# A change to a kernel

A Trainium2 kernel in raw Bass. Each change is traced through the code before it is run; then its result is given, and at the end why.

## The inputs

From the reference program:

~~~python
kernel_name = 'mk_adaln_d1_jaxref_r8_e971c3'
~~~

The reference program's inputs, by name, type and shape:

~~~text
L0_attn_x: float32 [1, 2048, 256]
L0_attn_w_qa: float32 [256, 96]
L0_attn_q_a_norm_w: float32 [96]
L0_attn_w_qb: float32 [96, 3072]
L0_attn_w_kva: float32 [256, 128]
L0_attn_kv_a_norm_w: float32 [64]
L0_attn_w_kvb: float32 [64, 4096]
L0_attn_w_o: float32 [2048, 256]
L0_ffn_w_gate: float32 [256, 8]
L0_ffn_wi_0: float32 [8, 256, 128]
L0_ffn_wi_1: float32 [8, 256, 128]
L0_ffn_wo: float32 [8, 128, 256]
L0_c: float32 [1, 256]
L0_wmod: float32 [256, 1536]
~~~

## The kernel

This version passes the check below. Parts that the changes do not touch are left out, as marked.

~~~python
import math
from contextlib import ExitStack
import numpy as np
import concourse.bass as bass
import concourse.mybir as mybir
F32 = mybir.dt.float32
F32R = mybir.dt.float32r
BF16 = mybir.dt.bfloat16
F16 = mybir.dt.float16
U32 = mybir.dt.uint32
ACT = mybir.ActivationFunctionType
ALU = mybir.AluOpType
AXX = mybir.AxisListType.X
P = 128
S, D = 2048, 256
H, QL, KVL = 16, 96, 64
DN, DR, DV = 128, 64, 128
E, M = 8, 128
NT = S // P
NP = H // 2
KD = D // P
BT = 4
NB = NT // BT
BW = BT * P
SCALE = 1.0 / math.sqrt(DN + DR)
# ... lines 26 to 32 stand in the diff
for _k, (_i, _h) in enumerate(ITEMS):
    FIRST.append(len(CHUNKS))
    for _c in range(_i // 4 + 1):
# ... lines 36 to 74 stand in the diff
    def sb(scope, name, shape, dt=F32):
        return scope.enter_context(nc.sbuf_tensor(name, shape, dt))
    def sem(name):
        return stack.enter_context(nc.semaphore(name))
    with stack:
# ... lines 80 to 86 stand in the diff
        neg_half = sb(stack, "neg_half", [P, 2 * BT])
        turnstile = sb(stack, "turnstile", [P, 1])
        attn = ExitStack()
        kt_a_hi = sb(attn, "kt_a_hi", [P, S], F32R)
        kt_a_lo = sb(attn, "kt_a_lo", [P, S], F32R)
        kt_b_hi = sb(attn, "kt_b_hi", [P, S], F32R)
        kt_b_lo = sb(attn, "kt_b_lo", [P, S], F32R)
        ql_hi = sb(attn, "ql_hi", [QL, S], F32R)
        ql_lo = sb(attn, "ql_lo", [QL, S], F32R)
        values = sb(attn, "values", [P, NT, 2 * KVL], F16)
        cos2 = sb(attn, "cos2", [P, S])
        sin2 = sb(attn, "sin2", [P, S])
        ident16 = sb(attn, "ident16", [P, P], BF16)
        mask16 = sb(attn, "mask16", [P, P], BF16)
        wq_dram = nc.dram_tensor("wq_parts", (2, NP + 1, QL, 3 * P), F32, kind="Internal").ap()
# ... lines 102 to 105 left out
def prepare(nc, sb, sem, k):
    bank, lat, ident, modc, gates, neg_half = k["bank"], k["lat"], k["ident"], k["modc"], k["gates"], k["neg_half"]
    turnstile = k["turnstile"]
    w_vo, wq_dram, values, ident16, mask16 = k["w_vo"], k["wq_dram"], k["values"], k["ident16"], k["mask16"]
    kt = [(k["kt_a_hi"], k["kt_a_lo"]), (k["kt_b_hi"], k["kt_b_lo"]), (k["ql_hi"], k["ql_lo"])]
    with ExitStack() as own:
        flat = lat[:, :, :].rearrange("p t n -> p (t n)")
        ends = np.cumsum([0, H * (DN + DR), H * (DN + DV), H * D, KD * 6 * D, NT * DR, NT * DR]).tolist()
        wqb, wkvb, wov, wm, ck, sk = (flat[:, a:b] for a, b in zip(ends[:-1], ends[1:]))
        wqb = wqb[0:QL].rearrange("p (h n) -> p h n", h=H)
        wkvb = wkvb[0:KVL].rearrange("p (h n) -> p h n", h=H)
        wov = wov.rearrange("p (h n) -> p h n", h=H)
        wm = wm.rearrange("p (k n) -> p k n", k=KD)
        ck = ck.rearrange("p (t n) -> p t n", t=NT)
        sk = sk.rearrange("p (t n) -> p t n", t=NT)
        xs = sb(own, "xs", [P, NT, D])
        wa = sb(own, "wa", [P, KD, QL + KVL + DR])
        qnw = sb(own, "qnw", [QL, 1])
        kvnw = sb(own, "kvnw", [KVL, 1])
        wqb_t = sb(own, "wqb_t", [P, H, QL])
        wk_t = sb(own, "wk_t", [P, H, KVL])
        wv_t = sb(own, "wv_t", [P, H, KVL])
# ... lines 128 to 135 left out
        junk = sb(own, "junk", [P, BT, QL + KVL])
# ... lines 137 to 144 left out
        n_kk = BT * (2 * KVL + DR)
        kk = gate_place[:, 0:n_kk].rearrange("p (t n) -> p t n", t=BT)
        krot = gate_place[:, n_kk:n_kk + BT * DR].rearrange("p (t n) -> p t n", t=BT)
# ... lines 148 to 157 left out
        def group_out(kind, g):
# ... lines 159 to 161 left out
            to = wk_t if kind == "k" else wv_t
            return to[:, 8 * g:8 * g + 8, :], bank[n][:, :].rearrange("p (h n) -> p h n", h=8)
        even, odd = (wqb.rearrange("p (g two) n -> p g two n", two=2)[:, :, :, DN:].rearrange(
            "p g two (i e) -> p g two i e", e=2)[:, :, :, :, e] for e in range(2))
        def pair_cols(w, at, e):
            return w[:, :, at:at + DR].rearrange("p g (i e) -> p g i e", e=2)[:, :, :, e]
        moves = []
        for at, hd in ((KVL, 0), (P, 1)):
            moves += [(at, 0, even[:, :, hd], 1.0), (at, 1, odd[:, :, hd], 1.0)]
        for at, hd in ((2 * P, 1), (2 * P + DR, 0)):
            moves += [(at, 0, odd[:, :, hd], -1.0), (at, 1, even[:, :, hd], 1.0)]
        def abs_view(w, g, hd):
            at = 0 if hd == 0 else P + DR
            return w[:, 4 * g:4 * g + 4, at:at + KVL], bank[g][0:QL, :].rearrange(
                "p (j two n) -> p j two n", two=2, n=KVL)[:, :, hd, :]
        with nc.Block() as block:
            @block.sync
            def _(sp):
                for kd in range(KD):
                    sp.dma_start(ccol[:, kd:kd + 1], k["c"][0, kd * P:kd * P + P].rearrange("(p a) -> p a", a=1)).then_inc(ld_mod, 16)
                sp.dma_start(wm, k["wmod"].rearrange("(k p) n -> p k n", p=P)).then_inc(ld_mod, 16)
                sp.dma_start(qnw[:, :], k["q_norm"].rearrange("(p a) -> p a", a=1)).then_inc(ld_qb, 16)
                sp.dma_start(wqb, k["w_qb"].rearrange("p (h n) -> p h n", h=H)).then_inc(ld_qb, 16)
                sp.dma_start(wa[:, :, 0:QL], k["w_qa"].rearrange("(k p) n -> p k n", p=P)).then_inc(ld_a, 16)
                sp.dma_start(wa[:, :, QL:], k["w_kva"].rearrange("(k p) n -> p k n", p=P)).then_inc(ld_a, 16)
                sp.dma_start(wov, k["w_o"].rearrange("(h p) n -> p h n", p=P)).then_inc(ld_o, 16)
                sp.wait_ge(wqh_ok, 4 + len(moves))
                sp.wait_ge(wql_ok, 4 + len(moves))
# ... lines 190 to 263 left out
            def _(dve):
# ... lines 265 to 310 left out
                with dve.Fori(0, NB) as b:
# ... lines 312 to 327 left out
                    for t in range(BT):
# ... lines 329 to 337 left out
                        to = krot[:, t, :].rearrange("p (i e) -> p i e", e=2)
                        for e in range(2):
                            dve.tensor_tensor(out=to[:, :, e], in0=swapped[:, :, 1 - e], in1=skt[:, :, e],
                                              op=ALU.mult).then_inc(kk_v, 1)
                    for n, (hi, lo) in enumerate(kt):
                        dve.wait_ge(hi_ok, b * 3 + n + 1)
                        rows = QL if n == 2 else P
                        at = bass.ds(b * BW, BW)
                        dve.tensor_tensor(out=lo[:, at], in0=bank[(6, 7, 0)[n]][0:rows, :], in1=hi[:, at].bitcast(F32),
                                          op=ALU.subtract).then_inc(lo_ok, 1)
            @block.tensor
            def _(pe):
                pe.wait_ge(ld_mod, 16 * (KD + 1))
                pe.wait_ge(silu_c, 1)
                for j, part in enumerate((0, 1, 3, 4)):
                    for kd in range(KD):
                        at = part * D + kd * P
                        for kk_ in range(KD):
                            last = pe.matmul(bank[0][:, j * KD + kd:j * KD + kd + 1], wm[:, kk_, at:at + P],
                                             csilu[:, kk_:kk_ + 1], start=(kk_ == 0), stop=(kk_ == KD - 1))
                last.then_inc(mod_mm, 1)
                pe.wait_ge(crep_ok, KD)
                for j, part in enumerate((2, 5)):
                    for kk_ in range(KD):
                        last = pe.matmul(bank[1][:, j * D:j * D + D], crep[:, kk_, :], wm[:, kk_, part * D:part * D + D],
                                         start=(kk_ == 0), stop=(kk_ == KD - 1))
                last.then_inc(mod_mm, 1)
# ... lines 365 to 368 left out
                for kind, g in groups:
                    n, step, rows, of = {"q": (g, 4, QL, wqb), "k": (4 + g, 8, KVL, wkvb), "v": (6 + g, 8, KVL, wkvb)}[kind]
                    at = DN if kind == "v" else 0
                    for j in range(step):
                        last = pe.transpose(bank[n][:, j * (BW // step):j * (BW // step) + rows],
                                            of[:, step * g + j, at:at + P], ident[0:rows, 0:rows])
                    last.then_inc(wt_mm, 1)
                pe.wait_ge(wt_a, 4)
                pe.wait_ge(wt_v, 4)
                for g in range(2):
                    for j in range(8):
                        last = pe.matmul(bank[g][0:QL, j * KVL:j * KVL + KVL], wqb_t[:, 8 * g + j, :], wk_t[:, 8 * g + j, :],
                                         start=True, stop=True)
                    last.then_inc(abs_mm, 1)
                pe.wait_ge(ld_o, 16)
                for n in range(NP // 2):
                    for j in range(4):
                        h = 4 * n + j
                        last = pe.matmul(bank[2 + n][(h % 2) * KVL:(h % 2) * KVL + KVL, (j // 2) * D:(j // 2) * D + D],
                                         wv_t[:, h, :], wov[:, h, :], start=True, stop=True)
                    last.then_inc(vo_mm, 1)
                pe.wait_ge(wql_ok, 4 + len(moves))
                pe.wait_ge(vo_ok, NP // 2)
                pe.wait_ge(ld_a, 32)
                with pe.Fori(0, NB) as b:
                    pe.wait_ge(xn_ok, b * BT + BT)
                    for kd in range(KD):
                        for t in range(BT):
                            last = pe.transpose(bank[kd][:, t * P:t * P + P], xn[:, t, kd * P:kd * P + P], ident[:, :])
                        last.then_inc(xt_mm, 1)
                    pe.wait_ge(ht_ok, b * KD + KD)
                    for t in range(BT):
                        for kd in range(KD):
                            last = pe.matmul(bank[2 + t][:, 0:QL + KVL + DR], ht[:, kd, t * P:t * P + P], wa[:, kd, :],
                                             start=(kd == 0), stop=(kd == KD - 1))
                        last.then_inc(a_mm, 1)
                    pe.wait_ge(kk_ok, b + 1)
                    for n, at in enumerate((0, KVL)):
                        for t in range(BT):
                            last = pe.transpose(bank[6 + n][:, t * P:t * P + P], kk[:, t, at:at + P], ident[:, :])
                        last.then_inc(kk_mm, 1)
                    for t in range(BT):
                        last = pe.transpose(bank[0][0:QL, t * P:t * P + P], qn[:, t, :], ident[:, :])
                    last.then_inc(kk_mm, 1)
def attend(nc, sb, sem, k):
    bank, lat, rowsum, ident, wq_dram, values = k["bank"], k["lat"], k["rowsum"], k["ident"], k["wq_dram"], k["values"]
    cos2, sin2, ident16, mask16 = k["cos2"], k["sin2"], k["ident16"], k["mask16"]
    kt_hi, kt_lo = (k["kt_a_hi"], k["kt_b_hi"]), (k["kt_a_lo"], k["kt_b_lo"])
    ql = (k["ql_hi"], k["ql_lo"])
    s_bank, t_bank, o_bank = bank[0:S_RING], bank[S_RING:S_RING + 2], bank[S_RING + 2]
    with ExitStack() as own:
        wq = [sb(own, f"wq_pair_{p}", [QL, 3 * P], F32R) for p in ("hi", "lo")]
        q_hi = sb(own, "q_hi", [P, 2, 2, BW], F32R)
        q_lo = sb(own, "q_lo", [P, 2, 2, BW], F32R)
        qf = sb(own, "qf", [P, 2, BW])
        qs = sb(own, "qs", [P, BW])
        probs = sb(own, "probs", [P, P_RING, BW])
        pt = sb(own, "pt", [P, PT_RING, BW])
        pt_lo = sb(own, "pt_lo", [P, PT_RING, BW], F16)
        mx = sb(own, "mx", [P, MX_RING, 4])
        nmx = sb(own, "nmx", [P, MX_RING])
        shift = sb(own, "shift", [P, MX_RING])
        wq_in = sem("wq_in")
        q_sum = sem("q_sum")
        q_hi_ok = sem("q_hi_ok")
        q_lo_ok = sem("q_lo_ok")
        sc_done = sem("sc_done")
        chunk_max = sem("chunk_max")
        row_max = sem("row_max")
        max_ok = sem("max_ok")
        exp_done = sem("exp_done")
        use_done = sem("use_done")
        bank_read = {e: sem(f"bank_read_{e}") for e in "av"}
        low_ok = {e: sem(f"low_ok_{e}") for e in "vp"}
        pv_done = sem("pv_done")
# ... lines 444 to 488 stand in the diff
                sp.wait_ge(wq_in, 32 * (NP + 1))
# ... lines 490 to 569 stand in the diff
                                dve.wait_ge(use_done, hp * NU + (BASE_USES + u + 1))
                                dve.wait_ge(pv_done, hp * NC + (CREDIT + s - PT_RING + 1))
                                dve.tensor_copy(full, bank_of(u)[:, 0:n * P]).then_inc(bank_read["v"], 1)
                            if low_on_vector(s):
# ... lines 574 to 591 stand in the diff
                pe.sem_inc(pv_done, CREDIT)
# ... lines 593 to 620 stand in the diff
                    wait_read(pe, hp, u - 2)
                    for j in range(n):
                        last = pe.transpose(bank_of(u)[:, j * P:j * P + P], probs[:, s % P_RING, j * P:j * P + P], ident[:, :])
                    last.then_inc(use_done, 1)
                def weigh(hp, s):
                    item, c, n = CHUNKS[s]
                    e = "v" if low_on_vector(s) else "p"
                    pe.wait_ge(low_ok[e], hp * LOWS[e] + lows(e, s + 1))
                    if s == FIRST[item]:
                        pe.wait_ge(sum_read, hp * NI + (item + 1))
                    for j in range(n):
                        key = 4 * c + j
                        high = cut(pt[:, s % PT_RING, j * P:j * P + P])
                        end = s == FIRST[item + 1] - 1 and j == n - 1
                        pe.matmul(o_bank[:, 0:2 * KVL], high, values[:, key, :], start=(c == 0 and j == 0), stop=False)
# ... lines 636 to 664 stand in the diff
    bank, lat, rowsum, ident, gates = k["bank"], k["lat"], k["rowsum"], k["ident"], k["gates"]
    modc, neg_half, w_vo, turnstile = k["modc"], k["neg_half"], k["w_vo"], k["turnstile"]
    with ExitStack() as own:
        xs = sb(own, "xs_again", [P, NT, D])
        wi = [sb(own, f"wi_{n}", [P, KD, E, M]) for n in range(2)]
        wo = sb(own, "wo_sb", [P, E, D])
        wg = sb(own, "wg", [P, KD, E])
        den = sb(own, "den", [P, BT, H])
        rden = sb(own, "rden", [P, BT, H])
        lat_n = sb(own, "lat_n", [P, 2, H, KVL])
        lat_t = sb(own, "lat_t", [P, 2, NP, P])
        y = sb(own, "y", [P, BT, D])
        stats = sb(own, "stats2", [P, BT, 6])
# ... lines 678 to 680 left out
        ht = sb(own, "ht2", [P, KD, BW])
# ... lines 682 to 694 left out
        silu = sb(own, "silu", [P, 2, BW])
        inner = sb(own, "inner", [P, 2, BW])
# ... lines 697 to 700 left out
        with nc.Block() as block:
            @block.sync
            def _(sp):
                sp.dma_start(xs[:, :, :], k["x"].rearrange("a (t p) d -> p (a t) d", p=P)).then_inc(q["x2_in"], 16)
                sp.dma_start(wg[:, :, :], k["w_gate"].rearrange("(k p) e -> p k e", p=P)).then_inc(q["wg_in"], 16)
                sp.dma_start(wo[:, :, :], k["wo"].rearrange("e p d -> p e d")).then_inc(q["wo_in"], 16)
                for n, w in enumerate(("wi_0", "wi_1")):
                    for kd in range(KD):
                        sp.dma_start(wi[n][:, kd], k[w].rearrange("e (k p) m -> k p e m", p=P)[kd]).then_inc(q["wi_in"], 16)
                rows = k["out"].rearrange("a (t p) d -> p (a t) d", p=P)
                with sp.Fori(0, NB) as b:
                    sp.wait_ge(q["down_read"], b * (BT * E) + BT * E)
                    sp.dma_start(rows[:, bass.ds(b * BT, BT), :], y[:, :, :]).then_inc(q["out_ok"], 16)
                sp.wait_ge(q["out_ok"], 16 * NB)
            @block.gpsimd
            def _(pool):
# ... lines 717 to 720 left out
                for e in range(E):
                    pool.tensor_tensor(out=wo[:, e, :], in0=wo[:, e, :], in1=gates[:, 1, :], op=ALU.mult).then_inc(q["wo_ok"], 1)
                with pool.Fori(0, NB) as b:
# ... lines 724 to 726 left out
            def _(act):
                with act.Fori(0, NB) as b:
                    for t in range(BT):
                        for half in range(2):
# ... lines 731 to 733 left out
                            act.activation(lat_t[:, t % 2, 4 * half:4 * half + 4, :],
                                           bank[half][:, :].rearrange("p (j n) -> p j n", n=P), ACT.Copy).then_inc(q["latt_ok"], 1)
                    for kd in range(KD):
                        act.wait_ge(q["xt2_mm"], b * KD + (kd + 1))
                        act.activation(ht[:, kd, :], bank[4 + kd][:, :], ACT.Identity, scale=modc[:, 3, kd:kd + 1],
                                       bias=modc[:, 2, kd:kd + 1]).then_inc(q["ht2_ok"], 1)
                    act.wait_ge(q["gap_ok"], b + 1)
                    act.activation(ratio[:, :], gap[:, :], ACT.Exp).then_inc(q["ratio_ok"], 1)
                    for e in range(E):
                        act.wait_ge(q["up_mm"], b * E + (e + 1))
                        if e >= 2:
                            act.wait_ge(q["inner_ok"], b * E + (e - 1))
                        act.activation(silu[:, e % 2, :], bank[(0, 6)[e % 2]][:, :], ACT.Silu).then_inc(q["silu_ok"], 1)
            @block.vector
            def _(dve):
# ... lines 749 to 755 stand in the diff
                    dve.wait_ge(q["rden_ok"], b + 1)
                    for t in range(BT):
                        if t >= 2:
                            dve.wait_ge(q["latt_mm"], b * 8 + (2 * t - 2))
                        dve.tensor_tensor(out=lat_n[:, t % 2], in0=lat[:, bass.ds(b * BT + t, 1), :].rearrange(
                            "p a (h n) -> p (a h) n", h=H), in1=rden[:, t, :].unsqueeze(2).to_broadcast([P, H, KVL]),
                            op=ALU.mult).then_inc(q["latn_ok"], 1)
                    with_x = xs[:, bass.ds(b * BT, BT), :]
                    for t in range(BT):
                        dve.wait_ge(q["att_mm"], b * BT + (t + 1))
                        dve.tensor_tensor(out=y[:, t, :], in0=bank[2 + t % 2][:, 0:D], in1=with_x[:, t, :],
                                          op=ALU.add).then_inc(q["y_ok"], 1)
# ... lines 768 to 775 left out
                    dve.tensor_scalar(rstd[:, :], mv[:, :, 1], LN_EPS, None, ALU.add).then_inc(q["var2_ok"], 1)
                    dve.wait_ge(q["rstd2_ok"], b + 1)
                    for t in range(BT):
                        dve.tensor_scalar(xn[:, t, :], y[:, t, :], mv[:, t, 0:1], rstd[:, t:t + 1], ALU.subtract,
                                          ALU.mult).then_inc(q["xn2_ok"], 1)
# ... lines 781 to 787 left out
                    dve.tensor_tensor(out=gap[:, :], in0=top[:, :, 1], in1=top[:, :, 0], op=ALU.subtract).then_inc(q["gap_ok"], 1)
# ... lines 789 to 793 left out
                    dve.tensor_scalar(total[:, :], ratio[:, :], 1.0, None, ALU.add).then_inc(q["tot_ok"], 1)
# ... lines 795 to 797 left out
                    dve.tensor_tensor(out=second_w[:, :], in0=ratio[:, :], in1=first_w[:, :], op=ALU.mult).then_inc(q["w2_ok"], 1)
                    dve.wait_ge(q["topf_ok"], b + 1)
                    dve.wait_ge(q["w2_ok"], b + 1)
                    for t in range(BT):
                        for n, (to, w) in enumerate(((route, first_w), (route2, second_w))):
                            dve.tensor_scalar(to[:, t, :], placesf[:, :], top_f[:, t, n:n + 1], w[:, t:t + 1], ALU.is_equal,
                                              ALU.mult).then_inc(q["route_a"], 1)
                    dve.wait_ge(q["route_a"], b * (2 * BT) + 2 * BT)
                    dve.tensor_tensor(out=route[:, :, :], in0=route[:, :, :], in1=route2[:, :, :], op=ALU.add).then_inc(q["route_ok"], 1)
                    dve.wait_ge(q["route_ok"], b + 1)
                    for e in range(E):
                        dve.wait_ge(q["silu_ok"], b * E + (e + 1))
                        dve.tensor_tensor(out=inner[:, e % 2, :], in0=silu[:, e % 2, :], in1=bank[(1, 7)[e % 2]][:, :],
                                          op=ALU.mult).then_inc(q["inner_ok"], 1)
                        for t in range(BT):
                            dve.wait_ge(q["down_mm"], b * (BT * E) + (BT * e + t + 1))
                            dve.scalar_tensor_tensor(out=y[:, t, :], in0=bank[2 + t][:, 0:D], scalar=route[:, t, e:e + 1],
                                                     in1=y[:, t, :], op0=ALU.mult, op1=ALU.add).then_inc(q["down_read"], 1)
                    dve.wait_ge(q["out_ok"], b * 16 + 16)
            @block.tensor
            def _(pe):
# ... lines 819 to 821 left out
                with pe.Fori(0, NB) as b:
                    def flip(t):
                        pe.wait_ge(q["latn_ok"], b * BT + (t + 1))
                        flat = lat_n[:, t % 2].rearrange("p h n -> p (h n)")
                        for half in range(2):
                            if t >= 1:
                                pe.wait_ge(q["latt_ok"], b * 8 + (2 * t - 1 + half))
                            for j in range(4):
                                at = (4 * half + j) * P
                                last = pe.transpose(bank[half][:, j * P:j * P + P], flat[:, at:at + P], ident[:, :])
                            last.then_inc(q["latt_mm"], 1)
                    def project(t):
# ... lines 834 to 836 left out
                        for g in range(NP):
                            last = pe.matmul(bank[2 + t % 2][:, 0:D], lat_t[:, t % 2, g, :], w_vo[:, g, :], start=(g == 0),
                                             stop=(g == NP - 1))
                        last.then_inc(q["att_mm"], 1)
# ... lines 841 to 844 left out
                    for kd in range(KD):
                        for t in range(BT):
                            last = pe.transpose(bank[4 + kd][:, t * P:t * P + P], xn[:, t, kd * P:kd * P + P], ident[:, :])
                        last.then_inc(q["xt2_mm"], 1)
                    pe.wait_ge(q["ht2_ok"], b * KD + KD)
                    for t in range(BT):
                        for kd in range(KD):
                            last = pe.matmul(bank[3][:, t * E:t * E + E], ht[:, kd, t * P:t * P + P], wg[:, kd, :],
                                             start=(kd == 0), stop=(kd == KD - 1))
                    last.then_inc(q["lg_mm"], 1)
                    def up(e):
                        if e >= 2:
                            pe.wait_ge(q["inner_ok"], b * E + (e - 1))
                        for n in range(2):
                            for kd in range(KD):
                                last = pe.matmul(bank[((0, 6)[e % 2], (1, 7)[e % 2])[n]][:, :], wi[n][:, kd, e, :], ht[:, kd, :],
                                                 start=(kd == 0), stop=(kd == KD - 1))
                        last.then_inc(q["up_mm"], 1)
# ... lines 863 to 872 left out
                            pe.matmul(bank[2 + t][:, 0:D], inner[:, e % 2, t * P:t * P + P], wo[:, e, :], start=True,
                                      stop=True).then_inc(q["down_mm"], 1)
NAMES = ["L0_attn_x", "L0_attn_w_qa", "L0_attn_q_a_norm_w", "L0_attn_w_qb", "L0_attn_w_kva", "L0_attn_kv_a_norm_w",
         "L0_attn_w_kvb", "L0_attn_w_o", "L0_ffn_w_gate", "L0_ffn_wi_0", "L0_ffn_wi_1", "L0_ffn_wo", "L0_c", "L0_wmod"]
def rotary_tables():
    inv = (np.float32(1.0) / np.float32(10000.0) ** (np.arange(0, DR, 2, dtype=np.float32) / np.float32(DR))).astype(np.float32)
    freqs = np.outer(np.arange(S, dtype=np.float32), inv).astype(np.float32)
    emb = np.concatenate((freqs, freqs), -1)
    return np.cos(emb).astype(np.float32), np.sin(emb).astype(np.float32)
def kernel(**inputs):
    import concourse.bacc as bacc
    from concourse.bass_utils import run_bass_kernel_spmd
# ... lines 885 to 891 stand in the diff
    out = nc.dram_tensor("out_0", (1, S, D), F32, kind="ExternalOutput").ap()
    adaln_block_kernel(nc, *args, out)
    result = run_bass_kernel_spmd(nc, [arrays], core_ids=[0])
    return result.results[0]["out_0"]
~~~

## The check

Each version is built for the chip and then run in the instruction-level simulator with its race detector on. The run must end, and the outputs must be finite and agree with the reference within bounds. A version can fail by a data race, a semaphore race, a deadlock, NaN or inf, wrong values, a read of memory that it has not written, or a refusal by the build. The simulator fills memory that was never written with NaN and refuses most reads of bytes that still belong to an earlier tile.

## Change 1, to the kernel above

~~~diff
--- before.py
+++ after.py
@@ -26,7 +26,8 @@
 LN_EPS, RMS_EPS = 1e-5, 1e-6
 MASKED = -1.0e30
 P_SHIFT = 10 * math.log(2.0)
-ITEMS = [(i, h) for i in range(NT) for h in range(2)]
+NG = NT // BT
+ITEMS = [(g + NG * j, h) for g in range(NG) for j in (3, 0, 2, 1) for h in range(2)]
 NI = len(ITEMS)
 CHUNKS = []
 FIRST = []
@@ -36,39 +37,41 @@
         CHUNKS.append((_k, _c, min(4, _i + 1 - 4 * _c)))
 NC = len(CHUNKS)
 FIRST.append(NC)
-S_RING, P_RING, PT_RING, MX_RING = 5, 8, 5, 8
+S_RING, P_RING, PT_RING, MX_RING = 5, 5, 5, 8
 assert NC % S_RING == NC % P_RING == NC % PT_RING == NI % MX_RING == 0
 CREDIT = 32
-PREP_ROUND = {8 * c + 1: c for c in range(4)}
-PREP_READS = (2, 2, 1)
+AHEAD, BEHIND = S_RING - 1, 3
+STEPS = range(NC + BEHIND)
+PREP = {FIRST[2 * BT * c]: c for c in range(NG)}
+PART_STEPS = (0, 2, 4)
+ADD_STEPS = (6, 7)
+PREP_READS = ({"v": 1, "a": 1}, {"v": 1, "a": 1}, {"v": 1})
 def evac_on_vector(s):
     return s % 4 == 3
 def low_on_vector(s):
     return s % 4 == 1
-ROUNDS = range(NI + 2)
-def chunks_of(item):
-    return list(range(FIRST[item], FIRST[item + 1])) if 0 <= item < NI else []
+def prep_at(s, steps):
+    return [(c, n) for start, c in PREP.items() for n, after in enumerate(steps) if start + after == s]
 USES = []
-for _r in ROUNDS:
-    USES += [("t", s) for s in chunks_of(_r - 1)]
-    if _r in PREP_ROUND:
-        USES += [("q", PREP_ROUND[_r], part) for part in range(len(PREP_READS))]
+for _s in range(NC):
+    USES += [("q", c, part) for c, part in prep_at(_s, PART_STEPS)] + [("t", _s)]
 NU = len(USES)
 assert NU % 2 == 0
 USE = {u: n for n, u in enumerate(USES)}
-def reader(u):
+def readers(u):
     if u[0] == "q":
-        return "v", PREP_READS[u[2]]
-    return ("v" if evac_on_vector(u[1]) else "a"), 1
+        return PREP_READS[u[2]]
+    return {"v" if evac_on_vector(u[1]) else "a": 1}
 def reads(e, n):
-    return sum(steps for who, steps in map(reader, USES[:n]) if who == e)
+    return sum(readers(u).get(e, 0) for u in USES[:n])
 READS = {e: reads(e, NU) for e in "av"}
-BASE_READS = {"a": CREDIT, "v": CREDIT + sum(PREP_READS)}
+FIRST_READS = {e: sum(r.get(e, 0) for r in PREP_READS) for e in "av"}
+BASE_READS = {e: CREDIT + FIRST_READS[e] for e in "av"}
 BASE_USES = CREDIT + len(PREP_READS)
 def lows(e, n):
     return sum(low_on_vector(s) == (e == "v") for s in range(n))
 LOWS = {e: lows(e, NC) for e in "vp"}
-MANY = [s for s in range(NC) if len(chunks_of(CHUNKS[s][0])) > 1]
+MANY = [s for s in range(NC) if ITEMS[CHUNKS[s][0]][0] >= 4]
 def adaln_block_kernel(nc, x, w_qa, q_norm, w_qb, w_kva, kv_norm, w_kvb, w_o, w_gate, wi_0, wi_1, wo, c, wmod,
                        cos_t, sin_t, cos_k, sin_k, out):
     stack = ExitStack()
@@ -80,7 +83,7 @@
         bank = [stack.enter_context(nc.psum_tensor(f"bank{n}", [P, BW], F32)) for n in range(8)]
         lat = sb(stack, "lat", [P, NT, H * KVL])
         w_vo = sb(stack, "w_vo", [P, NP, D])
-        rowsum = sb(stack, "rowsum", [P, NT, H, 4])
+        rowsum = sb(stack, "rowsum", [P, NT, H + 2, 4])
         ident = sb(stack, "ident", [P, P])
         gates = sb(stack, "gates", [P, 2, D])
         modc = sb(stack, "modc", [P, 4, KD])
@@ -444,45 +447,47 @@
         sum_read = sem("sum_read")
         zeroed = sem("zeroed")
         def wait_read(eng, hp, n):
-            e, steps = reader(USES[n % NU])
-            before = reads(e, n % NU) - (READS[e] if n < 0 else 0)
-            eng.wait_ge(bank_read[e], hp * READS[e] + (BASE_READS[e] + before + steps))
+            for e, steps in readers(USES[n % NU]).items():
+                before = reads(e, n % NU) - (READS[e] if n < 0 else 0)
+                eng.wait_ge(bank_read[e], hp * READS[e] + (BASE_READS[e] + before + steps))
         def bank_of(use):
             return t_bank[use % 2]
-        def query_products(pe, c, part, use):
+        def by_group(a, g):
+            return a[:, :].rearrange("p (t g n) -> p g t n", g=NG, n=P)[:, g]
+        def query_products(pe, g, part, use):
             w = [wq[p][:, part * P:part * P + P] for p in range(2)]
-            x = [ql[p][:, c * BW:c * BW + BW] for p in range(2)]
+            x = [by_group(ql[p], g) for p in range(2)]
+            to = bank_of(use)[:, :].rearrange("p (t n) -> p t n", n=P)
             for n, (a, b) in enumerate(((0, 0), (0, 1), (1, 0))):
-                last = pe.matmul(bank_of(use)[:, :], w[a], x[b], start=(n == 0), stop=(n == 2))
+                last = pe.matmul(to, w[a], x[b], start=(n == 0), stop=(n == 2))
             last.then_inc(use_done, 1)
-        def query_rotation(dve, c, use, done, read):
-            at = slice(c * BW, c * BW + BW)
-            for part, rot, rest in ((0, slice(DR, P), slice(0, DR)), (1, slice(0, DR), slice(DR, P))):
-                dve.wait_ge(use_done, done + part + 1)
-                of = bank_of(use + part)
-                dve.tensor_tensor(out=qf[rot, part, :], in0=of[rot, :], in1=cos2[rot, at], op=ALU.mult).then_inc(bank_read["v"], 1)
-                dve.tensor_copy(qf[rest, part, :], of[rest, :]).then_inc(bank_read["v"], 1)
-            dve.wait_ge(use_done, done + 3)
-            dve.tensor_tensor(out=qs[:, :], in0=bank_of(use + 2)[:, :], in1=sin2[:, at], op=ALU.mult).then_inc(bank_read["v"], 1)
-            dve.wait_ge(bank_read["v"], read)
-            for hd, rot in ((0, slice(DR, P)), (1, slice(0, DR))):
-                dve.tensor_tensor(out=qf[rot, hd, :], in0=qf[rot, hd, :], in1=qs[rot, :], op=ALU.add).then_inc(q_sum, 1)
-        def query_high(act, c, n):
-            for hd in range(2):
-                act.wait_ge(q_sum, n * 2 + (hd + 1))
-                act.activation(q_hi[:, c % 2, hd, :], qf[:, hd, :], ACT.Copy).then_inc(q_hi_ok, 1)
-        def query_low(pool, c, n):
-            for hd in range(2):
-                pool.wait_ge(q_hi_ok, n * 2 + (hd + 1))
-                pool.tensor_tensor(out=q_lo[:, c % 2, hd, :], in0=qf[:, hd, :], in1=q_hi[:, c % 2, hd, :].bitcast(F32),
-                                   op=ALU.subtract).then_inc(q_lo_ok, 1)
+        ROT, PLAIN = (slice(DR, P), slice(0, DR)), (slice(0, DR), slice(DR, P))
+        def query_cosine(dve, g, part, use):
+            at = slice(g * BW, g * BW + BW)
+            if part < 2:
+                rot = ROT[part]
+                dve.tensor_tensor(out=qf[rot, part, :], in0=bank_of(use)[rot, :], in1=cos2[rot, at],
+                                  op=ALU.mult).then_inc(bank_read["v"], 1)
+            else:
+                dve.tensor_tensor(out=qs[:, :], in0=bank_of(use)[:, :], in1=sin2[:, at], op=ALU.mult).then_inc(bank_read["v"], 1)
+        def query_plain(act, part, use):
+            act.activation(qf[PLAIN[part], part, :], bank_of(use)[PLAIN[part], :], ACT.Copy).then_inc(bank_read["a"], 1)
+        def query_sum(dve, hd):
+            dve.tensor_tensor(out=qf[ROT[hd], hd, :], in0=qf[ROT[hd], hd, :], in1=qs[ROT[hd], :], op=ALU.add).then_inc(q_sum, 1)
+        def query_high(act, g, hd, n):
+            act.wait_ge(q_sum, n * 2 + (hd + 1))
+            act.activation(q_hi[:, g % 2, hd, :], qf[:, hd, :], ACT.Copy).then_inc(q_hi_ok, 1)
+        def query_low(pool, g, hd, n):
+            pool.wait_ge(q_hi_ok, n * 2 + (hd + 1))
+            pool.tensor_tensor(out=q_lo[:, g % 2, hd, :], in0=qf[:, hd, :], in1=q_hi[:, g % 2, hd, :].bitcast(F32),
+                               op=ALU.subtract).then_inc(q_lo_ok, 1)
         with nc.Block() as block:
             @block.sync
             def _(sp):
                 for part in range(2):
                     sp.dma_start(wq[part][:, :].bitcast(F32), wq_dram[part, 0]).then_inc(wq_in, 16)
                 with sp.Fori(0, NP) as hp:
-                    sp.wait_ge(use_done, hp * NU + (BASE_USES + USE["q", 2, 2] + 1))
+                    sp.wait_ge(use_done, hp * NU + (BASE_USES + USE["q", NG - 2, 2] + 1))
                     for part in range(2):
                         sp.dma_start(wq[part][:, :].bitcast(F32),
                                      wq_dram[part, bass.ds(hp + 1, 1)].rearrange("g p n -> (g p) n")).then_inc(wq_in, 16)
@@ -490,80 +495,109 @@
             @block.gpsimd
             def _(pool):
                 pool.memset(rowsum[:, :, :, :], 0.0).then_inc(zeroed, 1)
-                query_low(pool, 0, 0)
+                for hd in range(2):
+                    query_low(pool, 0, hd, 0)
                 with pool.Fori(0, NP) as hp:
-                    for r in ROUNDS:
-                        for s in chunks_of(r - 1):
-                            if not low_on_vector(s):
-                                wait_read(pool, hp, USE["t", s])
-                                full = pt[:, s % PT_RING, 0:CHUNKS[s][2] * P]
-                                pool.tensor_tensor(out=pt_lo[:, s % PT_RING, 0:CHUNKS[s][2] * P], in0=full, in1=cut(full),
-                                                   op=ALU.subtract).then_inc(low_ok["p"], 1)
-                        if r in PREP_ROUND:
-                            c = PREP_ROUND[r]
-                            query_low(pool, (c + 1) % 4, hp * 4 + (c + 1))
+                    for step in range(1, NC + 1):
+                        s = step - 1
+                        if not low_on_vector(s):
+                            wait_read(pool, hp, USE["t", s])
+                            full = pt[:, s % PT_RING, 0:CHUNKS[s][2] * P]
+                            pool.tensor_tensor(out=pt_lo[:, s % PT_RING, 0:CHUNKS[s][2] * P], in0=full, in1=cut(full),
+                                               op=ALU.subtract).then_inc(low_ok["p"], 1)
+                        for c, hd in prep_at(step - 2, ADD_STEPS):
+                            query_low(pool, (c + 1) % NG, hd, hp * NG + (c + 1))
             @block.scalar
             def _(act):
                 act.sem_inc(exp_done, CREDIT)
                 act.sem_inc(bank_read["a"], CREDIT)
                 act.wait_ge(zeroed, 1)
-                query_high(act, 0, 0)
-                def exponentials(hp, s):
-                    item, c, n = CHUNKS[s]
+                for part in range(2):
+                    act.wait_ge(use_done, CREDIT + part + 1)
+                    query_plain(act, part, part - 3)
+                for hd in range(2):
+                    query_high(act, 0, hd, 0)
+                def exponentials(turn, s):
+                    item, c, n = CHUNKS[s % NC]
                     i, h = ITEMS[item]
-                    act.wait_ge(max_ok, hp * NI + (item + 1))
-                    u = USE["t", (s - P_RING) % NC] - (NU if s < P_RING else 0)
-                    act.wait_ge(use_done, hp * NU + (BASE_USES + u + 1))
+                    ahead = s // NC
+                    act.wait_ge(max_ok, turn * NI + (ahead * NI + item + 1))
+                    u = USE["t", (s - P_RING) % NC] + ((s - P_RING) // NC) * NU
+                    act.wait_ge(use_done, turn * NU + (BASE_USES + u + 1))
                     act.activation(probs[:, s % P_RING, 0:n * P], s_bank[s % S_RING][:, 0:n * P], ACT.Exp,
                                    bias=shift[:, item % MX_RING:item % MX_RING + 1],
-                                   accum_out=rowsum[:, i, bass.ds(hp * 2 + h, 1), c]).then_inc(exp_done, 1)
+                                   accum_out=rowsum[:, i, bass.ds(turn * 2 + (2 * ahead + h), 1), c]).then_inc(exp_done, 1)
                 def evacuate(hp, s):
                     u, n = USE["t", s], CHUNKS[s][2]
                     act.wait_ge(use_done, hp * NU + (BASE_USES + u + 1))
                     act.wait_ge(pv_done, hp * NC + (CREDIT + s - PT_RING + 1))
                     act.activation(pt[:, s % PT_RING, 0:n * P], bank_of(u)[:, 0:n * P], ACT.Copy).then_inc(bank_read["a"], 1)
+                with act.Fori(0, 1) as start:
+                    for s in range(BEHIND):
+                        exponentials(start, s)
                 with act.Fori(0, NP) as hp:
-                    for r in ROUNDS:
-                        moves = [s for s in chunks_of(r - 1) if not evac_on_vector(s)]
-                        for s in moves[:2]:
-                            evacuate(hp, s)
-                        moves = moves[2:]
-                        for s in chunks_of(r):
-                            exponentials(hp, s)
-                            if moves:
-                                evacuate(hp, moves.pop(0))
-                        for s in moves:
-                            evacuate(hp, s)
-                        if r in PREP_ROUND:
-                            c = PREP_ROUND[r]
-                            query_high(act, (c + 1) % 4, hp * 4 + (c + 1))
+                    for step in STEPS:
+                        if step >= BEHIND:
+                            exponentials(hp, step)
+                        for c, part in prep_at(step - 1, PART_STEPS):
+                            if part < 2:
+                                use = USE["q", c, part]
+                                act.wait_ge(use_done, hp * NU + (BASE_USES + use + 1))
+                                act.wait_ge(q_lo_ok, hp * (2 * NG) + (2 * (c + 1)))
+                                query_plain(act, part, use)
+                        if 1 <= step <= NC and not evac_on_vector(step - 1):
+                            evacuate(hp, step - 1)
+                        for c, hd in prep_at(step - 1, ADD_STEPS):
+                            query_high(act, (c + 1) % NG, hd, hp * NG + (c + 1))
             @block.vector
             def _(dve):
                 dve.sem_inc(bank_read["v"], CREDIT)
                 dve.sem_inc(sum_read, 1)
-                query_rotation(dve, 0, -3, CREDIT, BASE_READS["v"])
-                def maximum(hp, item):
-                    n_chunks, slot = len(chunks_of(item)), item % MX_RING
-                    for s in chunks_of(item):
-                        _, c, n = CHUNKS[s]
-                        of = s_bank[s % S_RING][:, 0:n * P]
-                        dve.wait_ge(sc_done, hp * NC + (s + 1))
-                        if n_chunks > 1:
-                            dve.tensor_reduce(out=mx[:, slot, c:c + 1], in_=of, axis=AXX, op=ALU.max).then_inc(chunk_max, 1)
-                        else:
-                            dve.tensor_reduce(out=nmx[:, slot:slot + 1], in_=of, axis=AXX, op=ALU.max,
-                                              negate=True).then_inc(row_max, 1)
+                for part in range(3):
+                    dve.wait_ge(use_done, CREDIT + part + 1)
+                    query_cosine(dve, 0, part, part - 3)
+                dve.wait_ge(bank_read["v"], BASE_READS["v"])
+                dve.wait_ge(bank_read["a"], BASE_READS["a"])
+                for hd in range(2):
+                    query_sum(dve, hd)
+                def maximum(turn, s):
+                    item, c, n = CHUNKS[s % NC]
+                    ahead, slot = s // NC, item % MX_RING
+                    n_chunks = FIRST[item + 1] - FIRST[item]
+                    of = s_bank[s % S_RING][:, 0:n * P]
+                    dve.wait_ge(sc_done, turn * NC + (s + 1))
                     if n_chunks > 1:
-                        dve.wait_ge(chunk_max, hp * len(MANY) + (MANY.index(FIRST[item + 1] - 1) + 1))
+                        dve.tensor_reduce(out=mx[:, slot, c:c + 1], in_=of, axis=AXX, op=ALU.max).then_inc(chunk_max, 1)
+                    else:
+                        dve.tensor_reduce(out=nmx[:, slot:slot + 1], in_=of, axis=AXX, op=ALU.max, negate=True).then_inc(row_max, 1)
+                    if c < n_chunks - 1:
+                        return
+                    if n_chunks > 1:
+                        dve.wait_ge(chunk_max, turn * len(MANY) + (ahead * len(MANY) + MANY.index(s % NC) + 1))
                         dve.tensor_reduce(out=nmx[:, slot:slot + 1], in_=mx[:, slot, 0:n_chunks], axis=AXX, op=ALU.max,
                                           negate=True).then_inc(row_max, 1)
-                    dve.wait_ge(row_max, hp * NI + (item + 1))
+                    dve.wait_ge(row_max, turn * NI + (ahead * NI + item + 1))
                     dve.tensor_scalar(shift[:, slot:slot + 1], nmx[:, slot:slot + 1], P_SHIFT, None, ALU.add).then_inc(max_ok, 1)
+                with dve.Fori(0, 1) as start:
+                    for s in range(AHEAD):
+                        maximum(start, s)
                 with dve.Fori(0, NP) as hp:
-                    for r in ROUNDS:
-                        if r < NI:
-                            maximum(hp, r)
-                        for s in chunks_of(r - 1):
+                    for step in STEPS:
+                        if step < NC:
+                            maximum(hp, step + AHEAD)
+                        if step >= BEHIND and step - BEHIND + 1 in FIRST:
+                            i, h = ITEMS[CHUNKS[step - BEHIND][0]]
+                            dve.wait_ge(pv_done, hp * NC + (CREDIT + step - BEHIND + 1))
+                            dve.tensor_reduce(out=lat[:, i, bass.ds(hp * (2 * KVL) + h * KVL, KVL)],
+                                              in_=o_bank[:, 0:2 * KVL].rearrange("p (a n) -> p n a", a=2), axis=AXX,
+                                              op=ALU.add).then_inc(sum_read, 1)
+                        for c, part in prep_at(step - 1, PART_STEPS):
+                            use = USE["q", c, part]
+                            dve.wait_ge(q_lo_ok, hp * (2 * NG) + (2 * (c + 1)))
+                            dve.wait_ge(use_done, hp * NU + (BASE_USES + use + 1))
+                            query_cosine(dve, (c + 1) % NG, part, use)
+                        if 1 <= step <= NC:
+                            s = step - 1
                             u, n = USE["t", s], CHUNKS[s][2]
                             full = pt[:, s % PT_RING, 0:n * P]
                             if evac_on_vector(s):
@@ -574,18 +608,10 @@
                                 wait_read(dve, hp, u)
                                 dve.tensor_tensor(out=pt_lo[:, s % PT_RING, 0:n * P], in0=full, in1=cut(full),
                                                   op=ALU.subtract).then_inc(low_ok["v"], 1)
-                        if r >= 2:
-                            i, h = ITEMS[r - 2]
-                            dve.wait_ge(pv_done, hp * NC + (CREDIT + FIRST[r - 1]))
-                            dve.tensor_reduce(out=lat[:, i, bass.ds(hp * (2 * KVL) + h * KVL, KVL)],
-                                              in_=o_bank[:, 0:2 * KVL].rearrange("p (a n) -> p n a", a=2), axis=AXX,
-                                              op=ALU.add).then_inc(sum_read, 1)
-                        if r in PREP_ROUND:
-                            c = PREP_ROUND[r]
-                            use = USE["q", c, 0]
-                            dve.wait_ge(q_lo_ok, hp * 8 + (2 * (c + 1)))
-                            read = hp * READS["v"] + (BASE_READS["v"] + reads("v", use + 3))
-                            query_rotation(dve, (c + 1) % 4, use, hp * NU + (BASE_USES + use), read)
+                        for c, hd in prep_at(step, ADD_STEPS):
+                            for part in (hd, 2):
+                                wait_read(dve, hp, USE["q", c, part])
+                            query_sum(dve, hd)
             @block.tensor
             def _(pe):
                 pe.sem_inc(use_done, CREDIT)
@@ -593,28 +619,30 @@
                 pe.wait_ge(wq_in, 32)
                 for part in range(3):
                     if part == 2:
-                        pe.wait_ge(bank_read["v"], CREDIT + PREP_READS[0])
+                        for e in "av":
+                            pe.wait_ge(bank_read[e], CREDIT + PREP_READS[0][e])
                     query_products(pe, 0, part, part - 3)
-                pe.wait_ge(bank_read["v"], BASE_READS["v"])
-                def scores(hp, item):
+                for e in "av":
+                    pe.wait_ge(bank_read[e], BASE_READS[e])
+                def scores(turn, s):
+                    item, c, n = CHUNKS[s % NC]
                     i, h = ITEMS[item]
-                    tok = (i % 4) * P
-                    q = [w[:, (i // 4) % 2, h, tok:tok + P] for w in (q_hi, q_lo)]
-                    if i % 4 == 0 and h == 0:
-                        pe.wait_ge(q_lo_ok, hp * 8 + (2 * (i // 4) + 2))
-                    for s in chunks_of(item):
-                        _, c, n = CHUNKS[s]
-                        to = s_bank[s % S_RING]
-                        cols = max(n * P, 2 * P)
-                        at = slice(c * BW, c * BW + cols)
-                        keys = [kt_hi[h][:, at], kt_lo[h][:, at]]
-                        last_chunk = s == FIRST[item + 1] - 1
-                        pe.wait_ge(exp_done, hp * NC + (CREDIT + s - S_RING + 1))
-                        for m, (a, b) in enumerate(((0, 0), (0, 1), (1, 0))):
-                            last = pe.matmul(to[:, 0:cols], q[a], keys[b], start=(m == 0), stop=(m == 2 and not last_chunk))
-                        if last_chunk:
-                            last = pe.matmul(to[:, (n - 1) * P:n * P], ident16[:, :], mask16[:, :], start=False, stop=True)
-                        last.then_inc(sc_done, 1)
+                    ahead, g = s // NC, i % NG
+                    tok = (i // NG) * P
+                    q = [w[:, g % 2, h, tok:tok + P] for w in (q_hi, q_lo)]
+                    if item % (2 * BT) == 0 and c == 0:
+                        pe.wait_ge(q_lo_ok, turn * (2 * NG) + (ahead * 2 * NG + 2 * g + 2))
+                    to = s_bank[s % S_RING]
+                    cols = max(n * P, 2 * P)
+                    at = slice(c * BW, c * BW + cols)
+                    keys = [kt_hi[h][:, at], kt_lo[h][:, at]]
+                    diagonal = s % NC == FIRST[item + 1] - 1
+                    pe.wait_ge(exp_done, turn * NC + (CREDIT + s - S_RING + 1))
+                    for m, (a, b) in enumerate(((0, 0), (0, 1), (1, 0))):
+                        last = pe.matmul(to[:, 0:cols], q[a], keys[b], start=(m == 0), stop=(m == 2 and not diagonal))
+                    if diagonal:
+                        last = pe.matmul(to[:, (n - 1) * P:n * P], ident16[:, :], mask16[:, :], start=False, stop=True)
+                    last.then_inc(sc_done, 1)
                 def transpose(hp, s):
                     u, n = USE["t", s], CHUNKS[s][2]
                     pe.wait_ge(exp_done, hp * NC + (CREDIT + s + 1))
@@ -636,29 +664,23 @@
                         last = pe.matmul(o_bank[:, 0:KVL], pt_lo[:, s % PT_RING, j * P:j * P + P], values[:, key, 0:KVL],
                                          start=False, stop=end)
                     last.then_inc(pv_done, 1)
+                with pe.Fori(0, 1) as start:
+                    for s in range(AHEAD):
+                        scores(start, s)
                 with pe.Fori(0, NP) as hp:
-                    for r in ROUNDS:
-                        if r < NI:
-                            scores(hp, r)
-                        new, old = chunks_of(r - 1), chunks_of(r - 2)
-                        for s in new[:2]:
-                            transpose(hp, s)
-                        for s in old[:2]:
-                            weigh(hp, s)
-                        new, old = new[2:], old[2:]
-                        while new or old:
-                            if new:
-                                transpose(hp, new.pop(0))
-                            if old:
-                                weigh(hp, old.pop(0))
-                        if r in PREP_ROUND:
-                            c = PREP_ROUND[r]
-                            if c == 3:
+                    for step in STEPS:
+                        if step < NC:
+                            scores(hp, step + AHEAD)
+                        if step >= BEHIND:
+                            weigh(hp, step - BEHIND)
+                        for c, part in prep_at(step, PART_STEPS):
+                            if c == NG - 1 and part == 0:
                                 pe.wait_ge(wq_in, hp * 32 + 64)
-                            for part in range(3):
-                                use = USE["q", c, part]
-                                wait_read(pe, hp, use - 2)
-                                query_products(pe, (c + 1) % 4, part, use)
+                            use = USE["q", c, part]
+                            wait_read(pe, hp, use - 2)
+                            query_products(pe, (c + 1) % NG, part, use)
+                        if step < NC:
+                            transpose(hp, step)
 def cut(a):
     return a.bitcast(BF16).rearrange("p (n e) -> p n e", e=2)[:, :, 1]
 def experts(nc, sb, sem, k):
@@ -749,7 +771,7 @@
                 dve.wait_ge(q["x2_in"], 16)
                 dve.wait_ge(q["place_f"], 1)
                 with dve.Fori(0, NB) as b:
-                    dve.tensor_reduce(out=den[:, :, :], in_=rowsum[:, bass.ds(b * BT, BT), :, :], axis=AXX,
+                    dve.tensor_reduce(out=den[:, :, :], in_=rowsum[:, bass.ds(b * BT, BT), 0:H, :], axis=AXX,
                                       op=ALU.add).then_inc(q["den_ok"], 1)
                     dve.wait_ge(q["den_ok"], b + 1)
                     dve.reciprocal(rden[:, :, :], den[:, :, :]).then_inc(q["rden_ok"], 1)
@@ -885,7 +907,8 @@
     nc = bacc.Bacc("TRN2", target_bir_lowering=False, num_devices=1)
     cos, sin = rotary_tables()
     signs = np.where(np.arange(DR) % 2 == 0, np.float32(-1), np.float32(1))
-    tables = {"rope_cos_by_feature": np.ascontiguousarray(cos.T), "rope_sin_by_feature": np.ascontiguousarray(sin.T),
+    grouped = [np.ascontiguousarray(t.reshape(BT, NG, P, DR).transpose(3, 1, 0, 2).reshape(DR, S)) for t in (cos, sin)]
+    tables = {"rope_cos_by_feature": grouped[0], "rope_sin_by_feature": grouped[1],
               "rope_cos_by_token": cos, "rope_sin_by_token": sin * signs}
     arrays = {f"in_{n}": np.ascontiguousarray(inputs[n]) for n in NAMES} | tables
     args = [nc.dram_tensor(n, a.shape, mybir.dt.from_np(a.dtype), kind="ExternalInput").ap() for n, a in arrays.items()]
~~~

### Trace

1. Hunks in order.
- Constants: `ITEMS` regrouped, `P_RING` 8 to 5, new `AHEAD`, `BEHIND`, `STEPS`, `PREP`, `PART_STEPS`, `ADD_STEPS`; `USES`, `readers`, `BASE_READS`, `MANY` redefined.
- `rowsum` becomes [P, NT, 18, 4].
- Query helpers: split by part and head; `ql` read through `by_group`; ScalarE copies the plain rows.
- Sync: the `wq` reload waits for `USE["q", NG - 2, 2]`.
- Pool, Scalar, Vector, PE: rounds become steps, with scores and maxima 4 chunks ahead, exponentials crossing the pair boundary, and one-trip prologue loops.
- Experts: `rowsum[..., 0:H, :]`.
- Host: rotary tables permuted by group.

2. Tables. Per group g the items have j = 3,3,0,0,2,2,1,1 with j+1 chunks each, which is 20 chunks. So `NC` = 80, `NI` = 32 and FIRST inside a group is 0,4,8,9,10,13,16,18. 80 % 5 = 0 and 32 % 8 = 0, so the assert holds. `PREP` = {0:0, 20:1, 40:2, 60:3}. `NU` = 80 + 12 = 92, which is even. In group c: q0 = 23c, t(20c) = 23c+1, t(+1) = 23c+2, q1 = 23c+3, t(+2) = 23c+4, t(+3) = 23c+5, q2 = 23c+6, t(+4) = 23c+7. `MANY` holds 72 chunks, those with i ≥ 4. `BASE_READS` is v 35, a 34; `BASE_USES` is 35.

3. Do tokens still match? Item i = g + 4j. `by_group` views ql as (t g n), so group g holds tiles g, g+4, g+8, g+12 in t order; `tok = (i // NG) * P` selects t = j. The table transpose (3,1,0,2) gives columns (g, t, n), read at `g * BW`. Keys and `values` keep natural order, `n` of the last chunk is g+1, and the mask lands on tile i. The key rotation uses the by-token tables, which are unchanged. Closed.

4. Prologue. PE writes uses -3, -2, -1 into t_bank 1, 0, 1. Part 2 waits for 33 on both `bank_read` semaphores, meaning part 0 was read by both engines. Vector reads 3 times (35), Scalar 2 times (34). `query_sum` waits for both, then Scalar rounds, then Pool gives `q_lo_ok` = 2. `scores(start, 0)` waits for 2; its exp wait is 28, covered by CREDIT. No cycle.

5. Can Vector and Scalar collide on one PSUM bank? For part 0 Vector reads partitions 64..127 and Scalar 0..63; part 1 is the reverse. The Trainium skill's PSUM page says that accesses in different 32-partition quadrants of one bank may coincide. The destination rows of `qf` are disjoint too. Part 2 has only Vector. No collision.

6. `wait_read` arithmetic. Use 0 calls n = -2: USES[90] = t(78), reader a, target 34 + (-1) + 1 = 34, already met. Use 1 calls n = -1: t(79), reader v, target 35, met. Middle: t(20c+3) is 23c+5 and waits for q1 = 23c+3, both readers. Vector and Scalar each handle the q part of step-1 before t(step-1), the same order as `USES`, so the counts name the intended reads. Each `bank_read` is raised by one engine.

7. Score ring. PE `scores(s+4)` at step s waits for exp(s-1), the previous owner of bank (s+4) % 5. exp(s) needs the maximum of its whole item, at most chunk s+3, which Vector did at step s-1. Does a four-chunk item at s0 block? Its fourth score, s0+3, needs exp(s0-2), an earlier item. It runs. Transpose(s) at PE step s needs exp(s), which Scalar runs at step s on maxima finished one step earlier.

8. Transpose ring and deadlock. At PE step 20c, t(20c) waits for the read of t(20c-1). Vector does that read at step 20c after `maximum(20c+4)`, whose score is already issued, and after the `lat` sum, whose `weigh(20c-3)` PE issues before the products. Scalar's evacuations follow exp(20c), whose maximum ended at Vector step 20c-1. t(20c+5) waits for q2, read by Vector at step 20c+5. Pool's `query_low` sits at steps 20c+8 and 20c+9, behind sums at Vector steps 20c+6 and 20c+7. Vector's low half waits for Scalar's evacuation, which needs nothing later. No cycle appears.

9. Smaller rings. `probs[s % 5]` waits for t(s-5). For s = 0 that is t(75) = 87, minus 92 = -5, target 31, met. `pt[s % 5]` waits for weigh(s-5), itself behind `low_ok`. Shift slots: `maximum(s)` follows scores(s), which follows exp(s-5); five chunks span fewer than eight items, so item k-8 is finished.

10. Crossing the pair boundary. Steps 76..79 score 80..83; the next turn begins at s = 4, count 84, continuous. Scalar's steps 80..82 exponentiate 80..82 and the next turn starts at 3. For s = 83 the `chunk_max` target is turn*72 + 72 + 4, and item 0's `max_ok` target is turn*32 + 33: both exact. `scores(80)` waits for `q_lo_ok` hp*8 + 10; c = 3 makes the count 2(4hp+4)+2 = hp*8+10. Exact.

11. Last turn. `rowsum` index is 14 + 2 + h, at most 17 of 18, and `0:H` drops it. These spare exponentials use query weights of entry 8 of `wq_dram`. The lines that fill that entry are left out. The previous code also loaded it and multiplied with it to form q, and `wq_dram` has NP+1 entries; NaN there would spoil only heads 16 and 17, but could count as NaN on the way. The printed lines show no such value.

12. `qf`, `qs`, `q_hi`. Both writers of the next `qf` wait for `q_lo_ok` hp*8 + 2(c+1), after Pool's last read, which follows Scalar's. `query_sum` waits for the v and a reads of part hd and of part 2, so the same-engine read after write has a semaphore, one of the cures that the Trainium skill's Vector engine page names. Scalar's read of its own plain rows is behind `q_sum`, which followed its `bank_read["a"]`. `q_hi` slot g % 2 was last read by scores issued by step 20c-5, complete before the exps ahead of step 20c+7.

13. `wq`: the reload follows q(2,2), the last product with the old pair; q(3,0) waits for hp*32 + 64. The final total is 288, as before.

14. `o_bank`: for each item end, step-2 is in FIRST, step 82 giving 80. Vector sums at last+3; PE's next item begins at step last+4 and waits for `sum_read` item+1, with the initial 1. `lat` columns are unchanged.

15. Low halves: Pool and Vector each go in chunk order, and `lows(e, s+1)` counts that. `zeroed` precedes every accumulator write.

16. Legality. The output [128, 4, 128] stays within one 2 KiB bank, 512 columns; the moving operand [96, 4, 128] is a view of `ql` in SBUF. Scalar reads PSUM and writes SBUF fp32. `den` input has three free dims (4 at stride 72, 16, 4), reduced along the innermost; the output is [P, 4, 16]. `rowsum` grows 512 bytes and `probs` shrinks 6144, so attention gets smaller; the totals of the other phases cannot be formed, and growth there is small.

17. Weighing. No count, ring or order fails on the printed lines. The riskiest new access is the exponentials of the next pair ahead of the loop edge; the `ahead` terms, the two spare `rowsum` heads and `0:H` close it. What remains are the unseen fill of `wq_dram` entry 8 and the bank shared by two readers, closed by quadrant. The forecast is a pass.

Verdict before the run: it passes the check (chance of passing: 87 in 100).

### Result

The version passed the check.

## Why change 1 passed

A near version failed with a data race:

~~~text
PsumBankConflict: PSUM bank conflict (core 0): PE WRITE(bank5) and the earlier Activation READ(bank5) both use PSUM bank 5, partitions 0-31, and nothing orders them: the earlier instruction is Activation instruction #87 and engine PE is only synchronized with Activation instructions through #86.
Prior Instruction I-1057 : ACT Activation wait:S[q_lo_ok]>=R[Activation_tmp_1054] out=[dt.float32@qf_set:[[1024, 64], [1, 512]]] in=[dt.float32@bank5_set:[[512, 64], [1, 512]], 0, 1, 0] func=ActivationFunctionType.Copy  update:S[bank_read_a]++1
[cut]
~~~

From that version to this one:

~~~diff
--- before.py
+++ after.py
@@ -540,6 +540,4 @@
                         if step >= BEHIND:
                             exponentials(hp, step)
-                        if 1 <= step <= NC and not evac_on_vector(step - 1):
-                            evacuate(hp, step - 1)
                         for c, part in prep_at(step - 1, PART_STEPS):
                             if part < 2:
@@ -548,4 +546,6 @@
                                 act.wait_ge(q_lo_ok, hp * (2 * NG) + (2 * (c + 1)))
                                 query_plain(act, part, use)
+                        if 1 <= step <= NC and not evac_on_vector(step - 1):
+                            evacuate(hp, step - 1)
                         for c, hd in prep_at(step - 1, ADD_STEPS):
                             query_high(act, (c + 1) % NG, hd, hp * NG + (c + 1))
@@ -592,4 +592,9 @@
                                               in_=o_bank[:, 0:2 * KVL].rearrange("p (a n) -> p n a", a=2), axis=AXX,
                                               op=ALU.add).then_inc(sum_read, 1)
+                        for c, part in prep_at(step - 1, PART_STEPS):
+                            use = USE["q", c, part]
+                            dve.wait_ge(q_lo_ok, hp * (2 * NG) + (2 * (c + 1)))
+                            dve.wait_ge(use_done, hp * NU + (BASE_USES + use + 1))
+                            query_cosine(dve, (c + 1) % NG, part, use)
                         if 1 <= step <= NC:
                             s = step - 1
@@ -604,9 +609,4 @@
                                 dve.tensor_tensor(out=pt_lo[:, s % PT_RING, 0:n * P], in0=full, in1=cut(full),
                                                   op=ALU.subtract).then_inc(low_ok["v"], 1)
-                        for c, part in prep_at(step - 1, PART_STEPS):
-                            use = USE["q", c, part]
-                            dve.wait_ge(q_lo_ok, hp * (2 * NG) + (2 * (c + 1)))
-                            dve.wait_ge(use_done, hp * NU + (BASE_USES + use + 1))
-                            query_cosine(dve, (c + 1) % NG, part, use)
                         for c, hd in prep_at(step, ADD_STEPS):
                             for part in (hd, 2):
~~~

`wait_read` turns a use number into a count on `bank_read`, so it is right only if each reading engine raises its semaphore in the order of `USES`, where a query part stands before the transpose of the same step. ScalarE now keeps that order: `query_plain(act, part, use)` comes before `evacuate(hp, step - 1)`.

In the near version `evacuate` came first. Take group 0, turn 0. The prologue leaves `bank_read["a"]` at 34. PE's transpose of chunk 1 is use 2 in `t_bank[0]`, which is bank5, and waits for use 0 at 35. Evacuating chunk 0, which is use 1 and sits in the other bank, raises the count to 35 while `query_plain` of use 0 may still read bank5. PE may then write it.

The message fits. The ACT Copy reads 64 partitions of bank5 into `qf` and waits on `q_lo_ok`; the overlap includes partitions 0-31, so it is part 0. PE is synchronized through #86 only, and the copy is #87. The turn and group are not printed; group 0 is likely, while group 2 has the same parity (use 46).

The VectorE move changes no order of increments: query parts fall at chunks with s % 4 of 0 or 2, where VectorE neither evacuates nor makes a low half. The rule, that a count names a read only in increment order, comes from the code; the message confirms it.

On a chip. No chip run of this version is shown, and a pass in the simulator leaves that open.

The trace in hindsight. The forecast was right. Step 6 decided it: it recounts `wait_read` and states that both engines take the query part before the transpose, "the same order as `USES`", which is exactly what the near version broke on ScalarE. Step 5 covers the other bank risk, two readers in separate quadrants.



Step 17 ranks the loop edge as the riskiest access; its counts hold on recount (`max_ok` turn*32 + 33, `chunk_max` turn*72 + 76), but the near version's run shows the read order was the more fragile point. Step 11 rested on left-out lines for entry 8 of `wq_dram`; the pass settles in the simulator that no NaN was reported there. Step 16 left the other phases' space totals open; the build's acceptance settles them.

To carry over. When waits compute a semaphore target from a list of uses and a change reorders or splits the reads of a shared PSUM ring, check for each reading engine that its increments come in the list's order, since another use's increment can otherwise satisfy the count.
